# A change to a kernel

A Trainium2 kernel in raw Bass. Each change is traced through the code before it is run; then its result is given, and at the end why.

## The inputs

From the reference program:

~~~python
kernel_name = 'mk_vit_tower_cls_d1_tok_img256_r4_bac19c'
~~~

The reference program's inputs, by name, type and shape:

~~~text
x: float32 [8, 64, 128, 64]
cls_tok: float32 [1, 1, 64]
L0_tok_W: float32 [64, 1152]
L0_attn_WQ: float32 [64, 64]
L0_attn_WK: float32 [64, 64]
L0_attn_WV: float32 [64, 64]
L0_ffn_Wr: float32 [64, 8]
L0_ffn_br: float32 [8]
L0_ffn_W1: float32 [8, 64, 64]
L0_ffn_b1: float32 [8, 64]
L0_ffn_g1: float32 [8, 64]
L0_ffn_be1: float32 [8, 64]
L0_ffn_m1: float32 [8, 64]
L0_ffn_v1: float32 [8, 64]
L0_ffn_W2: float32 [8, 64, 64]
L0_ffn_b2: float32 [8, 64]
L0_ffn_g2: float32 [8, 64]
L0_ffn_be2: float32 [8, 64]
L0_ffn_m2: float32 [8, 64]
L0_ffn_v2: float32 [8, 64]
L0_ffn_Wo: float32 [8, 64, 64]
L0_ffn_bo: float32 [8, 64]
~~~

## The kernel

This version passes the check below. Parts that the changes do not touch are left out, as marked.

~~~python
from contextlib import ExitStack
import numpy as np
import concourse.bass as bass
from concourse import mybir
F32 = mybir.dt.float32
F32R = mybir.dt.float32r
ALU = mybir.AluOpType
ACT = mybir.ActivationFunctionType
AX = mybir.AxisListType.X
NB, C, T, V = 8, 64, 128, 64
D = 64
NTOK = 16
PATCH = 16
STEP = 8
S = V * NTOK
NT = S // 128
NF = PATCH // 2 + 1
NRI = 2 * NF
EVEN, ODD = (NF + 1) // 2, NF // 2
NEXP, NPAIR = 8, 4
CH = 512
QG = 4
SCALE = 1.0 / np.sqrt(D)
EPS_SUM = 1e-9
EPS_LN = 1e-5
EPS_BN = 1e-3
def dft_table():
    p = np.arange(PATCH)[:, None]
    f = np.arange(NF)[None, :]
    re = np.cos(2 * np.pi * p * f / PATCH) / np.sqrt(PATCH)
    im = -np.sin(2 * np.pi * p * f / PATCH) / np.sqrt(PATCH)
    im[:, [0, NF - 1]] = 0.0
    co = np.stack([re, im], 1)
    order = [(i, g) for i in range(2) for g in range(0, NF, 2)] + [(i, g) for i in range(2) for g in range(1, NF, 2)]
    flat = np.stack([co[:, i, g] for i, g in order], 1)
    out = np.zeros((128, 5, NRI))
    for half in range(2):
        for r in range(4):
            out[64 * half:64 * half + 64, r] = flat[4 * half + r]
    pad = flat[STEP:].sum(0)
    pad[2 * EVEN:] *= -1
    out[64:, 4] = pad
    return out.reshape(128, 5 * NRI).astype(np.float32)
def tower(nc, x, cls_tok, tok_W, WQ, WK, WV, Wr, br, W1, b1, g1, be1, m1, v1,
          W2, b2, g2, be2, m2, v2, Wo, bo, ident_in, dft_in, out):
    ctx = ExitStack()
    def sb(name, shape, dt=F32):
        return ctx.enter_context(nc.sbuf_tensor(name, shape, dt))
    def pb(name, shape, dt=F32):
        return ctx.enter_context(nc.psum_tensor(name, shape, dt))
    def sem(name):
        return ctx.enter_context(nc.semaphore(name))
    with ctx:
        XW = sb("XW", [128, NPAIR * (S + 128)])
        X1 = sb("X1", [128, 4096])
        X = [x_[:, 0:4096].rearrange("p (j r v) -> p j r v", j=16, r=4) for x_ in (XW, X1)]
        WB = XW[:, 0:4096].rearrange("p (e s) -> p e s", e=NEXP)
        Z = sb("Z", [128, S])
        Zv = Z[:, 0:CH].rearrange("p (v n) -> p v n", n=NTOK)
        H = sb("H", [128, NB, NT * D])
# ... lines 61 to 63 left out
        prod = sb("prod", [128, NT, 2, D])
        xc2 = sb("xc2", [128, NT, D])
        e232 = sb("e232", [128, NT, D])
        facc = sb("facc", [128, 1, CH])
        eT = [sb(f"eT{i}", [128, CH]) for i in range(2)]
        G = [sb(f"G{i}", [128, S]) for i in range(2)]
        EP = sb("EP", [128, 3, S])
        PT = [sb(f"PT{g}", [128, 4 * (g + 1), CH]) for g in range(2)]
        UT = sb("UT", [128, CH])
# ... lines 73 to 77 left out
              for h_ in (sb("h1", [128, 2 * NPAIR * CH])[:, :], X1[:, :])]
        t2b = sb("t2b", [128, NPAIR, CH])
        ident = sb("ident", [128, 128])
        dft = sb("dft", [128, 5, NRI])
        Wef = sb("Wef", [128, 5, 2, D])
        A32 = sb("A32", [128, 2, D])
        AT32 = sb("AT32", [64, D])
        qkv = sb("qkv", [64, 3, D])
        WVT = sb("WVT", [128, D])
        e0B = sb("e0B", [128, D])
        c0B = sb("c0B", [128, D])
        c1B = sb("c1B", [128, D])
        e0T = sb("e0T", [64, 128])
        ag = sb("ag", [128, 2, D])
        agT = sb("agT", [128, 4])
        v0B = sb("v0B", [128, D])
        w00 = sb("w00", [128, 1])
# ... lines 95 to 103 left out
        bnr = sb("bnr", [10 * NPAIR, 128])
# ... lines 105 to 131 left out
        Hs = H[:, 2:8, :].rearrange("p b n -> p (b n)")
        dgs, s2B = Hs[:, 0:CH], Hs[:, CH:CH + NPAIR * D]
        EPs = EP[:, :, :].rearrange("p a n -> p (a n)")
        Wraw = EPs[0:64, 768:768 + NRI * C].rearrange("p (g c) -> p g c", c=C)
        WTe = EPs[:, 1920:1920 + 640].rearrange("p (d g) -> p d g", d=D)
        WTo = EPs[:, 2560:2560 + 512].rearrange("p (d g) -> p d g", d=D)
        prE = prod[:, :, :, :].rearrange("p a b c -> p (a b c)")[:, 0:640].rearrange("p (d g) -> p d g", d=D)
        prO = Z[:, 0:512].rearrange("p (d g) -> p d g", d=D)
        sumE = e232[:, 0:5, :]
        sumO = xc2[:, 0:5, :]
        wT = EPs[0:NEXP, 0:9 * 128]
        gx = [EPs[:, 1152:2176].rearrange("p (t n) -> p t n", t=NT), prod[:, :, :, :].rearrange("p t s d -> p t (s d)")]
# ... lines 144 to 148 left out
        Sp = [pb(f"Sp{i}", [128, 2 * CH]) for i in range(2)]
        PTp = [pb(f"PTp{i}", [128, CH]) for i in range(2)]
        MM = pb("MM", [128, 2 * CH])
        M0, M1 = MM[:, 0:CH], MM[:, CH:2 * CH]
        L1p = [[Sp[i][:, CH * c:CH * c + CH] for c in range(2)] for i in range(2)]
        L2p = [PTp[0], PTp[1]]
        ld_first, ld_w, ld_ffn, ld_bn, st_cls = (
            sem(n) for n in "ld_first ld_w ld_ffn ld_bn st_cls".split())
        ld_x = [sem(f"ld_x{q}") for q in range(2)]
        wt_copied, evn_mul, evn_sum, odd_mul, odd_sum = (
            sem(n) for n in "wt_copied evn_mul evn_sum odd_mul odd_sum".split())
        y_ready, z_done, zt_ready, h_done = (
            sem(n) for n in "y_ready z_done zt_ready h_done".split())
        n1_sum, n1_mean, n1_cent, n1_sq, n1_ss, n1_var, n1_rstd = (
# ... lines 163 to 184 left out
        once = {
# ... lines 186 to 189 left out
                bn_row bn_neg bn_neg bn_c2 bn_c2
                k_exp k_sq k_eTc q_cmc q_exp q_bcc q_bcc q_bcc q_bcc q_wTc q_wTc
                c_h1 c_h1 c_h1 c_h1 c_y""".split(),
            "dve_steps": """c_sum c_mean c_cent wef_done wef_done c_ss c_e0 c_w00p c_w00
                k_max k_max2 k_neg k_p0 k_tot k_rc k_a0 k_sum k_mean k_cent k_ss k_e2
                bn_bo q_lga q_lgb q_mx q_sub q_sum q_rc q_w q_gx q_gx q_gx q_gx q_wbc c_t""".split(),
            "pe_steps": """wraw_T wraw_T wraw_T bn_T a_ready c_e0T c_vec bn_rows k_r0T k_eT q_lf q_lg
                q_bc q_bc q_bc q_bc q_wT q_wb c_l1 c_l2 c_l3 c_tr""".split(),
        }
        pool_steps, act_steps, dve_steps, pe_steps = (sem(engine) for engine in once)
        def nth(step, n):
            engine, = (steps for steps in once.values() if step in steps)
            return [0, *(place + 1 for place, name in enumerate(engine) if name == step)][max(n, 0)]
        def up_to_last(batches):
            return min(batches, NB) if isinstance(batches, int) else batches
        def at(value):
            return max(value, 0) if isinstance(value, int) else value
        def bc(ap, n):
            return ap.unsqueeze(2).to_broadcast([ap.shape[0], ap.shape[1], n])
        def bct(ap, n):
            return ap.unsqueeze(1).to_broadcast([ap.shape[0], n, ap.shape[1]])
        def Hb(b, t0=0, n=NT):
            return H[:, bass.ds(b, 1), t0 * D:(t0 + n) * D].rearrange("p a (t d) -> p (a t) d", d=D)
        def chunks(t):
            if t < QG:
                return [(t, 0, t + 1)]
            return [(QG + 2 * (t - QG), 0, QG), (QG + 2 * (t - QG) + 1, QG, t - QG + 1)]
        NCH = 12
        def place(t):
            return 2 * (t % QG) + t // QG
        block = ctx.enter_context(nc.Block())
        @block.sync
        def _(sp):
            sp.dma_start(Wraw, tok_W.rearrange("d (g c) -> d g c", c=C)).then_inc(ld_first, 16)
            sp.dma_start(dft[:, :, :], dft_in.rearrange("p (r g) -> p r g", r=5)).then_inc(ld_first, 16)
            sp.dma_start(ident[:, :], ident_in).then_inc(ld_first, 16)
            for n, src in enumerate((WQ, WK, WV)):
                sp.dma_start(qkv[:, n, :], src).then_inc(ld_w, 16)
            sp.dma_start(c0B[:, :], cls_tok[0, :, :].to_broadcast([128, D])).then_inc(ld_w, 16)
            for n, src in enumerate((g1, g2, v1, v2, b1, b2, m1, m2, be1, be2)):
                sp.dma_start(bnr[NPAIR * n:NPAIR * n + NPAIR, :], src.rearrange("(a s) k -> a (s k)", s=2)).then_inc(ld_bn, 16)
            def load_x(b, q):
                sp.wait_ge(y_ready, at(b - 1))
                for half in range(2):
                    src = x[bass.ds(b, 1), :, :, :].rearrange("a c (j h r) v -> (a c) j h (r v)", h=2, r=4)
                    sp.dma_start(X[q][64 * half:64 * half + 64, :, :, :].rearrange("p j r v -> p j (r v)"),
                                 src[:, :, half, :]).then_inc(ld_x[q], 16)
            load_x(0, 0)
            load_x(1, 1)
            for half in range(2):
                sp.dma_start(W1f[64 * half:64 * half + 64, :].rearrange("p (e h) -> p e h", e=NEXP),
                               W1.rearrange("e d h -> d e h")).then_inc(ld_ffn, 16)
            for half in range(2):
                sp.dma_start(W2f[64 * half:64 * half + 64, :, :],
                               W2.rearrange("(a s) h k -> s h a k", s=2)[half, :, :, :]).then_inc(ld_ffn, 16)
            for half in range(2):
                sp.dma_start(Wof[64 * half:64 * half + 64, :, :], Wo.rearrange("e h k -> h e k")).then_inc(ld_ffn, 16)
            sp.wait_ge(pool_steps, nth("wr_z", 1))
            for c in range(2):
                sp.dma_start(WrB[64 * c:64 * c + 64, NEXP * c:NEXP * c + NEXP], Wr).then_inc(ld_ffn, 16)
            sp.dma_start(bo_s[:, :], bo).then_inc(ld_ffn, 16)
            sp.dma_start(brB[:, :], br.rearrange("(a e) -> a e", a=1).to_broadcast([128, NEXP])).then_inc(ld_ffn, 16)
            with sp.Fori(1, NB // 2) as j:
                load_x(2 * j, 0)
                load_x(2 * j + 1, 1)
            def store(k, b, c):
                sp.wait_ge(o_done, at(k + 2))
                dst = out[bass.ds(b, 1), 1 + CH * c:1 + CH * (c + 1), :].rearrange("a (t p) d -> p (a t) d", p=128)
                sp.dma_start(dst, O32[c][:, :, :]).then_inc(st_half[c], 16)
            sp.wait_ge(o_done, 1)
            sp.dma_start(out[:, 0, :], Oc[:, :]).then_inc(st_cls, 16)
            with sp.Fori(0, NB) as b:
                store(2 * b, b, 0)
                store(2 * b + 1, b, 1)
            sp.wait_ge(st_half[0], at(16 * NB))
            sp.wait_ge(st_half[1], at(16 * NB))
            sp.wait_ge(st_cls, 16)
        @block.gpsimd
        def _(pool):
# ... lines 269 to 272 left out
            pool.memset(cst[:, 8:16], -0.5).then_inc(pool_steps, 1)
            pool.memset(agT[:, :], 0.0).then_inc(pool_steps, 1)
            pool.memset(WrB[:, :], 0.0).then_inc(pool_steps, 1)
            pool.memset(facc[:, :, :], 0.0).then_inc(facc_done, 1)
            pool.wait_ge(ld_first, 48)
            pool.wait_ge(wt_copied, 3)
            for r in range(5):
                pool.wait_ge(odd_sum, at(r))
                pool.tensor_tensor(prO, WTo, bct(dft[:, r, 2 * EVEN:NRI], D), ALU.mult).then_inc(odd_mul, 1)
            pool.wait_ge(dve_steps, nth("c_ss", 1))
            pool.tensor_scalar(st[:, 2, 0:1], st[:, 1, 0:1], 1.0 / D, EPS_LN, ALU.mult, ALU.add).then_inc(pool_steps, 1)
            pool.wait_ge(pool_steps, nth("c_var", 1))
            pool.wait_ge(pool_steps, nth("const_set", 1))
# ... lines 286 to 310 left out
            def tri(b, t):
                pool.wait_ge(exp_done, at(8 * b + t + 1))
                pool.sem_inc(passed_pool)
                blk_ = EP[:, t % 2, 128 * t:128 * t + 128]
                pool.affine_select(out=blk_, in_=blk_, compare_op=ALU.is_ge, fill=0.0, base=0,
                                   pattern=[[-1, 128]], channel_multiplier=1).then_inc(tri_done, 1)
# ... lines 317 to 336 left out
            def feat_sum(b):
                pool.wait_ge(e2t_done, at(b + 1))
                pool.sem_inc(passed_pool)
                pool.wait_ge(facc_done, at(b + 1))
                pool.sem_inc(passed_pool)
                pool.tensor_tensor(facc[:, :, :], facc[:, :, :], E2T[:, bass.ds(b, 1), :], ALU.add).then_inc(facc_done, 1)
# ... lines 343 to 369 left out
            def class_h():
                pool.wait_ge(dve_steps, nth("k_a0", 1))
                pool.tensor_tensor(ccx[:, :], v0B[0:8, :], clsS[:, 6:7].to_broadcast([8, D]), ALU.mult).then_inc(pool_steps, 1)
                pool.wait_ge(pool_steps, nth("k_h1", 1))
                pool.tensor_tensor(h2c[:, :], ccx[:, :], c0B[0:8, :], ALU.add).then_inc(pool_steps, 1)
            def class_rstd():
                pool.wait_ge(dve_steps, nth("k_ss", 1))
                pool.tensor_scalar(clsS[:, 10:11], clsS[:, 9:10], 1.0 / D, EPS_LN, ALU.mult, ALU.add).then_inc(pool_steps, 1)
                pool.wait_ge(pool_steps, nth("k_var", 1))
                pool.tensor_tensor(clsS[:, 11:12], clsS[:, 10:11], cst[0:8, 8:9], ALU.pow).then_inc(pool_steps, 1)
# ... lines 380 to 387 left out
            def resid(b, c):
                hb = Hb(b, QG * c, QG)
                pool.tensor_tensor(hb, hb, wob[:, QG * c:QG * c + QG, :], ALU.add).then_inc(hw_done, 1)
# ... lines 391 to 396 left out
        def _(act):
            def copy(dst, src):
                return act.activation(dst, src, ACT.Copy)
            for n in range(3):
                act.wait_ge(pe_steps, nth("wraw_T", n + 1))
                if n < 2:
                    src = Sp[n][:, 0:CH] if n == 0 else Sp[1][:, 0:CH]
                if n == 0:
                    copy(WTe[:, :, 0:5], Sp[0][:, 0:5 * D].rearrange("p (g d) -> p d g", d=D)).then_inc(wt_copied, 1)
                elif n == 1:
                    copy(WTe[:, :, 5:10], Sp[0][:, CH:CH + 5 * D].rearrange("p (g d) -> p d g", d=D)).then_inc(wt_copied, 1)
                else:
                    copy(WTo, Sp[1][:, 0:8 * D].rearrange("p (g d) -> p d g", d=D)).then_inc(wt_copied, 1)
            act.wait_ge(pe_steps, nth("a_ready", 1))
            for i in range(2):
                copy(A32[:, i, :], M1[:, 0:D]).then_inc(act_steps, 1)
            copy(AT32[:, :], M1[0:64, D:2 * D]).then_inc(act_steps, 1)
            copy(WVT[:, :], M1[:, 2 * D:3 * D]).then_inc(act_steps, 1)
            copy(bn[:, :, :, :], M1[:, 320:360].rearrange("p (n l a) -> p n l a", n=5, l=2)).then_inc(act_steps, 1)
            act.wait_ge(dve_steps, nth("c_cent", 1))
            act.activation(e0B[:, :], c1B[:, :], ACT.Square).then_inc(act_steps, 1)
            act.wait_ge(pe_steps, nth("c_e0T", 1))
            copy(e0T[:, :], M1[0:64, 3 * D:3 * D + 128]).then_inc(act_steps, 1)
            act.wait_ge(pe_steps, nth("c_vec", 1))
            copy(ag[:, :, :], M1[:, 0:2 * D].rearrange("p (a d) -> p a d", a=2)).then_inc(act_steps, 1)
            copy(v0B[:, :], M1[:, 2 * D:3 * D]).then_inc(act_steps, 1)
            act.wait_ge(pool_steps, nth("ag_z", 1))
            for c in range(2):
                copy(agT[64 * c:64 * c + 64, 2 * c:2 * c + 2], M1[64 * c:64 * c + 64, 384:386]).then_inc(act_steps, 1)
            def z_copy(b):
                act.wait_ge(y_ready, at(b + 1))
                act.wait_ge(zt_ready, at(b))
                copy(Zv, M0[:, :].rearrange("p (n v) -> p v n", n=NTOK)).then_inc(z_done, 1)
            def h_copy(b):
                act.wait_ge(zt_ready, at(b + 1))
                copy(Hb(b).rearrange("p (c i) d -> p c i d", c=2), M0[:, :].rearrange("p (i c d) -> p c i d", c=2, d=D))\
                    .then_inc(h_done, 1)
            def ln1_sq(b, q):
                act.wait_ge(n1_cent, at(b + 1))
                act.activation(sq[:, :, :], xc[:, :, :], ACT.Square).then_inc(n1_sq, 1)
            def et_copy(b, q):
                act.wait_ge(et_ready, at(b + 1))
                copy(eT[q][:, :], M1[:, :]).then_inc(et_done, 1)
            def g_copy(b, q):
                act.wait_ge(g_ready, at(b + 1))
                copy(G[q][:, CH:S], PTp[0][:, :]).then_inc(g1_done, 1)
                copy(G[q][:, 0:CH], M1[:, :]).then_inc(g0_done, 1)
            def expo(b, q, t):
                act.wait_ge(negm_done, at(8 * b + t + 1))
                act.wait_ge(p_done, at(8 * b + t - 1))
                n = 128 * (t + 1)
                act.activation(EP[:, t % 2, 0:n], Sp[t % 2][:, 0:n], ACT.Exp, bias=negm[q][:, t:t + 1],
                               scale=SCALE).then_inc(exp_done, 1)
# ... lines 450 to 457 left out
            def u_copy(b, g):
                act.wait_ge(u_ready, at(2 * b + g + 1))
                act.wait_ge(o_ready, at(2 * b + g))
                copy(UT[:, :], M1[:, :]).then_inc(u_done, 1)
            def class_exp(b, g):
                act.wait_ge(p0_arg, at(2 * b + g + 1))
                act.activation(pz[:, 1, :], pz[:, 0, :], ACT.Exp).then_inc(p0_exp, 1)
            def ln2_sq(b):
                act.wait_ge(n2_cent, at(b + 1))
                act.wait_ge(e2t_ready, at(b))
                act.activation(e232[:, :, :], xc2[:, :, :], ACT.Square).then_inc(n2_sq, 1)
            def e2t_copy(b):
                act.wait_ge(e2t_ready, at(b + 1))
                copy(E2T[:, bass.ds(b, 1), :], M1[:, :].unsqueeze(1)).then_inc(e2t_done, 1)
            z_copy(0)
            h_copy(0)
            ln1_sq(0, 0)
            act.wait_ge(pe_steps, nth("bn_rows", 1))
            copy(s2B, PTp[0][:, 0:NPAIR * D]).then_inc(act_steps, 1)
            act.wait_ge(pool_steps, nth("bn_c2z", 1))
            for s, c2 in enumerate((PTp[0][:, 256:260], PTp[1][:, 256:260])):
# ... lines 479 to 523 left out
            def h1_pair(b, p):
                for c in range(2):
                    act.wait_ge(l1_ready, at(8 * b + 2 * p + c + 1))
                    act.wait_ge(l2_ready, at(8 * (b - 1) + 2 * p - 6))
                    act.activation(h1[b % 2][:, c, p, :], L1p[p % 2][c], ACT.Relu, bias=c1[:, p:p + 1],
                                   scale=s1[:, p:p + 1]).then_inc(h1_done, 1)
# ... lines 530 to 562 left out
            def y_copy(b, c):
                act.wait_ge(l3_ready, at(4 * b + 4))
                act.wait_ge(tr_ready, at(2 * b + c - 1))
                copy(yT[c][:, :], (M0, M1)[c][:, :]).then_inc(y_done, 1)
# ... lines 567 to 586 left out
            y_copy(NB - 1, 1)
        @block.vector
        def _(dve):
            dve.wait_ge(ld_first, 48)
            dve.wait_ge(ld_w, 64)
            dve.reduce_sum(st[:, 0, 0:1], c0B[:, :], AX).then_inc(dve_steps, 1)
            dve.wait_ge(dve_steps, nth("c_sum", 1))
            dve.tensor_scalar(st[:, 0, 0:1], st[:, 0, 0:1], -1.0 / D, None, ALU.mult).then_inc(dve_steps, 1)
            dve.wait_ge(dve_steps, nth("c_mean", 1))
            dve.tensor_scalar(c1B[:, :], c0B[:, :], st[:, 0, 0:1], None, ALU.add).then_inc(dve_steps, 1)
            dve.wait_ge(wt_copied, 2)
            for r in range(5):
                dve.wait_ge(evn_sum, at(r))
                dve.tensor_tensor(prE, WTe, bct(dft[:, r, 0:2 * EVEN], D), ALU.mult).then_inc(evn_mul, 1)
                dve.wait_ge(evn_mul, at(r + 1))
                dve.reduce_sum(sumE[:, r, :], prE, AX).then_inc(evn_sum, 1)
                dve.wait_ge(odd_mul, at(r + 1))
                dve.reduce_sum(sumO[:, r, :], prO, AX).then_inc(odd_sum, 1)
            dve.wait_ge(evn_sum, 5)
            dve.wait_ge(odd_sum, 5)
            dve.tensor_tensor(Wef[:, :, 0, :], sumE, sumO, ALU.add).then_inc(dve_steps, 1)
            dve.tensor_tensor(Wef[:, :, 1, :], sumE, sumO, ALU.subtract).then_inc(dve_steps, 1)
            dve.wait_ge(act_steps, nth("c_sq", 1))
            dve.reduce_sum(st[:, 1, 0:1], e0B[:, :], AX).then_inc(dve_steps, 1)
            dve.wait_ge(pool_steps, nth("c_rstd", 1))
            dve.tensor_scalar(e0B[:, :], c1B[:, :], st[:, 3, 0:1], None, ALU.mult).then_inc(dve_steps, 1)
            dve.wait_ge(act_steps, nth("c_vecc", 2))
            dve.wait_ge(dve_steps, nth("c_e0", 1))
            dve.tensor_tensor(c1B[:, :], e0B[:, :], ag[:, 1, :], ALU.mult).then_inc(dve_steps, 1)
            dve.wait_ge(dve_steps, nth("c_w00p", 1))
            dve.reduce_sum(w00[:, :], c1B[:, :], AX).then_inc(dve_steps, 1)
            def ln1_centre(b):
                dve.wait_ge(h_done, at(b + 1))
                dve.sem_inc(passed_dve)
                dve.reduce_sum(st[:, 0, :], Hb(b), AX).then_inc(n1_sum, 1)
                dve.wait_ge(n1_sum, at(b + 1))
                dve.tensor_scalar(st[:, 0, :], st[:, 0, :], -1.0 / D, None, ALU.mult).then_inc(n1_mean, 1)
                dve.wait_ge(n1_mean, at(b + 1))
                dve.tensor_tensor(xc[:, :, :], Hb(b), bc(st[:, 0, :], D), ALU.add).then_inc(n1_cent, 1)
            def ln1_ss(b, q):
                dve.wait_ge(n1_sq, at(b + 1))
                dve.reduce_sum(st[:, 1, :], sq[:, :, :], AX).then_inc(n1_ss, 1)
            def ln1_e(b, q):
                dve.wait_ge(n1_rstd, at(b + 1))
                dve.wait_ge(u_ready, at(2 * (b - 1)))
                dve.tensor_tensor(e32[q][:, :, :].rearrange("p (i c) d -> p c i d", c=2),
                                  xc[:, :, :].rearrange("p (c i) d -> p c i d", c=2),
                                  st[:, 3, :].rearrange("p (c i) -> p c i", c=2).unsqueeze(3).to_broadcast([128, 2, QG, D]),
                                  ALU.mult).then_inc(e_done, 1)
            def ln1_sr(b, q):
                dve.wait_ge(sr_ready, at(b + 1))
                dve.tensor_copy(sr[q][:, :, :], Sp[0][:, 0:2 * NT].rearrange("p (t s) -> p t s", s=2)).then_inc(sr_done, 1)
                dve.wait_ge(sr_done, at(b + 1))
                dve.reduce_max(r0max[:, bass.ds(b, 1)], sr[q][:, :, 1], AX).then_inc(r0_done, 1)
            def smax(b, q, t):
                dve.wait_ge(s_ready, at(8 * b + t + 1))
                dve.reduce_max(rmax[:, t:t + 1], Sp[t % 2][:, :], AX).then_inc(max_done, 1)
                dve.wait_ge(max_done, at(8 * b + t + 1))
                dve.tensor_scalar(negm[q][:, t:t + 1], rmax[:, t:t + 1], sr[q][:, place(t), 0:1], -SCALE,
                                  ALU.max, ALU.mult).then_inc(negm_done, 1)
# ... lines 647 to 653 left out
            def class_arg(b, q, g):
                ts = slice(QG * g, QG * g + QG)
                dve.wait_ge(pv_done, at(2 * b + g))
                dve.scalar_tensor_tensor(out=pz[:, 0, :], in0=sr[q][:, g:NT:2, 0], scalar=SCALE, in1=negm[q][:, ts],
                                         op0=ALU.mult, op1=ALU.add).then_inc(p0_arg, 1)
# ... lines 659 to 671 left out
            def o_norm(b, g):
                dve.wait_ge(o_ready, at(2 * b + g + 1))
                dve.wait_ge(h2_done, at(2 * b + g))
                dve.tensor_tensor(ot[:, :, :], M1[:, 0:QG * D].rearrange("p (t d) -> p t d", d=D), bc(pz[:, 3, :], D),
                                  ALU.mult).then_inc(ot_done, 1)
# ... lines 677 to 684 left out
            def ln2_ss(b):
                dve.wait_ge(n2_sq, at(b + 1))
                dve.reduce_sum(st2[:, 1, :], e232[:, :, :], AX).then_inc(n2_ss, 1)
            def ln2_e(b):
                dve.wait_ge(n2_rstd, at(b + 1))
                dve.tensor_tensor(e2tok, xc2[:, :, :].rearrange("p (c i) d -> p c i d", c=2),
                                  st2[:, 3, :].rearrange("p (c i) -> p c i", c=2).unsqueeze(3).to_broadcast([128, 2, QG, D]),
                                  ALU.mult).then_inc(e2_done, 1)
            ln1_centre(0)
            ln1_ss(0, 0)
            ln1_e(0, 0)
            ln1_sr(0, 0)
            smax(0, 0, 0)
            def class_max():
                dve.wait_ge(pe_steps, nth("k_r0T", 1))
                dve.reduce_max(clsS[:, 0:1], M0[0:8, 0:128], AX).then_inc(dve_steps, 1)
                dve.wait_ge(dve_steps, nth("k_max", 1))
                dve.tensor_scalar(clsS[:, 1:2], clsS[:, 0:1], w00[0:8, 0:1], -SCALE, ALU.max, ALU.mult).then_inc(dve_steps, 1)
                dve.wait_ge(dve_steps, nth("k_max2", 1))
                dve.scalar_tensor_tensor(out=clsS[:, 2:3], in0=w00[0:8, 0:1], scalar=SCALE, in1=clsS[:, 1:2],
                                         op0=ALU.mult, op1=ALU.add).then_inc(dve_steps, 1)
# ... lines 706 to 722 left out
            def class_ss():
                dve.wait_ge(act_steps, nth("k_sq", 1))
                dve.reduce_sum(clsS[:, 9:10], e2c[:, :], AX).then_inc(dve_steps, 1)
# ... lines 726 to 803 left out
            def spread(i):
                for s in range(2):
                    w_ = gw9[:, 0:NT, 2 * i + s].rearrange("p (j c) -> p j c", c=2).unsqueeze(3).to_broadcast([128, QG, 2, D])
                    ins = dve.tensor_copy(gx[i % 2][:, QG * s:QG * s + QG, :].rearrange("p j (c d) -> p j c d", c=2), w_)
                ins.then_inc(dve_steps, 1)
# ... lines 809 to 857 left out
        @block.tensor
        def _(pe):
            ON = dict(start=True, stop=True)
            pe.wait_ge(ld_first, 48)
            order = [NF * i + g for i in range(2) for g in range(0, NF, 2)] + [NF * i + g for i in range(2) for g in range(1, NF, 2)]
            for n, gidx in enumerate(order):
                bank, c0 = (Sp[0], D * n) if n < 5 else (Sp[0], CH + D * (n - 5)) if n < 10 else (Sp[1], D * (n - 10))
                for row in (0, 64):
                    ins = pe.matmul(bank[row:row + 64, c0:c0 + D], Wraw[:, gidx, :], ident[0:64, 0:64], **ON)
                if n in (4, 9, 17):
                    ins.then_inc(pe_steps, 1)
            pe.wait_ge(ld_w, 64)
            pe.wait_ge(ld_bn, 160)
            pe.transpose(M1[:, 320:360], bnr[:, :], ident[0:40, 0:40]).then_inc(pe_steps, 1)
            pe.matmul(M1[0:64, D:2 * D], qkv[:, 1, :], qkv[:, 0, :], **ON)
            for row in (0, 64):
                pe.matmul(M1[row:row + 64, 0:D], qkv[:, 0, :], qkv[:, 1, :], **ON)
                ins = pe.matmul(M1[row:row + 64, 2 * D:3 * D], qkv[:, 2, :], ident[0:64, 0:64], **ON)
            ins.then_inc(pe_steps, 1)
            def y_piece(b, q, n):
                if n == 0:
                    pe.wait_ge(ld_x[q], at(16 * b + 32 - 16 * q))
                    pe.wait_ge(h_done, at(b))
                for c in range(2):
                    vs = slice(32 * c, 32 * c + 32)
                    if n < 4:
                        pe.matmul(M0[64 * c:64 * c + 64, :], Wef[:, n, 0, :], X[q][:, :, n, vs],
                                  start=(n == 0), stop=False, skip_group_check=True)
                    else:
                        pe.matmul(M0[64 * c:64 * c + 64, 0:CH - 32], Wef[:, n - 4, 1, :], X[q][:, 1:16, n - 4, vs],
                                  start=False, stop=False, skip_group_check=True)
                if n == 7:
                    for c in range(2):
                        ins = pe.matmul(M0[64 * c:64 * c + 64, CH - 32:CH], Wef[:, 4, 1, :], X[q][:, 15, 3, 32 * c:32 * c + 32],
                                        start=False, stop=True, skip_group_check=True)
                    ins.then_inc(y_ready, 1)
            def z_turn(b):
                pe.wait_ge(z_done, at(b + 1))
                for i in range(QG):
                    ins = pe.transpose(M0[:, 128 * i:128 * i + 128], Z[:, 128 * i:128 * i + 128], ident[:, :])
                ins.then_inc(zt_ready, 1)
            def e_turn(b, q):
                pe.wait_ge(e_done, at(b + 1))
                pe.wait_ge(ot_done, at(2 * (b - 1)))
                for i in range(QG):
                    ins = pe.transpose(M1[:, 128 * i:128 * i + 128], e32[q][:, 2 * i:2 * i + 2, :], ident[:, :])
                ins.then_inc(et_ready, 1)
# ... lines 905 to 911 left out
            def sr_turn(b, q):
                pe.wait_ge(p_done, at(8 * b - 1))
                for i in range(QG):
                    ins = pe.matmul(Sp[0][:, 4 * i:4 * i + 4], eT[q][:, 128 * i:128 * i + 128], agT[:, :], **ON)
                ins.then_inc(sr_ready, 1)
# ... lines 917 to 958 left out
            def e2_turn(b):
                pe.wait_ge(e2_done, at(b + 1))
                for i in range(QG):
                    ins = pe.transpose(M1[:, 128 * i:128 * i + 128], e232[:, 2 * i:2 * i + 2, :], ident[:, :])
                ins.then_inc(e2t_ready, 1)
            pe.wait_ge(dve_steps, nth("wef_done", 2))
            for n in range(4):
                y_piece(0, 0, n)
            pe.wait_ge(dve_steps, nth("c_e0", 1))
            pe.wait_ge(act_steps, nth("bn_Tc", 1))
            pe.transpose(M1[0:64, 3 * D:3 * D + 128], e0B[:, :], ident[:, :]).then_inc(pe_steps, 1)
            pe.wait_ge(act_steps, nth("c_e0Tc", 1))
            pe.matmul(M1[:, 0:D], e0T[:, :], AT32[:, :], **ON)
            pe.matmul(M1[:, D:2 * D], e0T[:, :], A32[0:64, 0, :], **ON)
            for c in range(2):
                pe.matmul(M1[64 * c:64 * c + 64, 384:385], AT32[:, :], e0T[:, 0:1], **ON)
            pe.matmul(M1[:, 385:386], A32[0:64, :, :], e0T[:, 0:1], **ON)
            pe.matmul(M1[:, 2 * D:3 * D], e0T[:, :], WVT[0:64, :], **ON).then_inc(pe_steps, 1)
            for n in range(4, 8):
                y_piece(0, 0, n)
            z_turn(0)
            pe.wait_ge(pool_steps, nth("bn_diag", 1))
            for s in range(2):
                pe.matmul(PTp[0][64 * s:64 * s + 64, 0:NPAIR * D], onesf[:, 0:64],
# ... lines 983 to 986 left out
                    ins = pe.matmul(PTp[s][64 * c:64 * c + 64, 256:260], ident[rows, rows], bn_c[rows, 1, :], **ON)
            ins.then_inc(pe_steps, 1)
            for n in range(8):
                y_piece(1, 1, n)
            pe.wait_ge(act_steps, nth("c_vecc", 2))
            pe.wait_ge(act_steps, nth("c_ag", 2))
            e_turn(0, 0)
# ... lines 994 to 1077 left out
            def turn_out(b, c):
                pe.wait_ge(y_done, at(2 * b + c + 1))
                for i in range(QG):
                    ins = pe.transpose((M0, M1)[c][:, 128 * i:128 * i + 128], yT[c][:, 128 * i:128 * i + 128], ident[:, :])
                ins.then_inc(tr_ready, 1)
# ... lines 1083 to 1186 left out
_INS = ['x', 'cls_tok', 'L0_tok_W', 'L0_attn_WQ', 'L0_attn_WK', 'L0_attn_WV', 'L0_ffn_Wr', 'L0_ffn_br', 'L0_ffn_W1',
        'L0_ffn_b1', 'L0_ffn_g1', 'L0_ffn_be1', 'L0_ffn_m1', 'L0_ffn_v1', 'L0_ffn_W2', 'L0_ffn_b2', 'L0_ffn_g2',
        'L0_ffn_be2', 'L0_ffn_m2', 'L0_ffn_v2', 'L0_ffn_Wo', 'L0_ffn_bo']
_OUTS = [((NB, S + 1, D), 'float32')]
def kernel(**inputs):
# ... lines 1192 to 1201 left out
    for name, a in arrays.items():
        args.append(nc.dram_tensor(name, a.shape, _mybir.dt.from_np(a.dtype), kind="ExternalInput").ap())
    for i, (shape, dtype) in enumerate(_OUTS):
        dt = _mybir.dt.from_np(_np.dtype(dtype))
        args.append(nc.dram_tensor(f"out_{i}_dram", shape, dt, kind="ExternalOutput").ap())
# ... lines 1207 to 1211 left out
~~~

## The check

Each version is built for the chip and then run in the instruction-level simulator with its race detector on. The run must end, and the outputs must be finite and agree with the reference within bounds. A version can fail by a data race, a semaphore race, a deadlock, NaN or inf, wrong values, a read of memory that it has not written, or a refusal by the build. The simulator fills memory that was never written with NaN and refuses most reads of bytes that still belong to an earlier tile.

## Change 1, to the kernel above

~~~diff
--- before.py
+++ after.py
@@ -16,7 +16,8 @@
 NT = S // 128
 NF = PATCH // 2 + 1
 NRI = 2 * NF
-EVEN, ODD = (NF + 1) // 2, NF // 2
+NANG = 34
+PADF = (0, 1, 3, 5, 7)
 NEXP, NPAIR = 8, 4
 CH = 512
 QG = 4
@@ -25,22 +26,14 @@
 EPS_LN = 1e-5
 EPS_BN = 1e-3
 def dft_table():
-    p = np.arange(PATCH)[:, None]
-    f = np.arange(NF)[None, :]
-    re = np.cos(2 * np.pi * p * f / PATCH) / np.sqrt(PATCH)
-    im = -np.sin(2 * np.pi * p * f / PATCH) / np.sqrt(PATCH)
-    im[:, [0, NF - 1]] = 0.0
-    co = np.stack([re, im], 1)
-    order = [(i, g) for i in range(2) for g in range(0, NF, 2)] + [(i, g) for i in range(2) for g in range(1, NF, 2)]
-    flat = np.stack([co[:, i, g] for i, g in order], 1)
-    out = np.zeros((128, 5, NRI))
-    for half in range(2):
-        for r in range(4):
-            out[64 * half:64 * half + 64, r] = flat[4 * half + r]
-    pad = flat[STEP:].sum(0)
-    pad[2 * EVEN:] *= -1
-    out[64:, 4] = pad
-    return out.reshape(128, 5 * NRI).astype(np.float32)
+    circle = np.exp(-2j * np.pi * np.arange(PATCH) / PATCH) / np.sqrt(PATCH)
+    circle = np.where(np.abs(circle.real) < 1e-9, 0.0, circle.real) + 1j * np.where(np.abs(circle.imag) < 1e-9, 0.0, circle.imag)
+    turns = [circle[a % PATCH] for a in range(NANG)]
+    pads = [sum(circle[(p * f) % PATCH] for p in range(STEP)) for f in PADF]
+    co = np.array(turns + pads)
+    out = np.zeros((128, NANG + len(PADF)))
+    out[:64], out[64:] = co.real, co.imag
+    return out.astype(np.float32)
 def tower(nc, x, cls_tok, tok_W, WQ, WK, WV, Wr, br, W1, b1, g1, be1, m1, v1,
           W2, b2, g2, be2, m2, v2, Wo, bo, ident_in, dft_in, out):
     ctx = ExitStack()
@@ -78,7 +71,8 @@
               for h_ in (sb("h1", [128, 2 * NPAIR * CH])[:, :], X1[:, :])]
         t2b = sb("t2b", [128, NPAIR, CH])
         ident = sb("ident", [128, 128])
-        dft = sb("dft", [128, 5, NRI])
+        dft = sb("dft", [128, NANG + len(PADF)])
+        eye2 = sb("eye2", [128, D])
         Wef = sb("Wef", [128, 5, 2, D])
         A32 = sb("A32", [128, 2, D])
         AT32 = sb("AT32", [64, D])
@@ -132,12 +126,8 @@
         Hs = H[:, 2:8, :].rearrange("p b n -> p (b n)")
         dgs, s2B = Hs[:, 0:CH], Hs[:, CH:CH + NPAIR * D]
         EPs = EP[:, :, :].rearrange("p a n -> p (a n)")
-        Wraw = EPs[0:64, 768:768 + NRI * C].rearrange("p (g c) -> p g c", c=C)
-        WTe = EPs[:, 1920:1920 + 640].rearrange("p (d g) -> p d g", d=D)
-        WTo = EPs[:, 2560:2560 + 512].rearrange("p (d g) -> p d g", d=D)
-        prE = prod[:, :, :, :].rearrange("p a b c -> p (a b c)")[:, 0:640].rearrange("p (d g) -> p d g", d=D)
-        prO = Z[:, 0:512].rearrange("p (d g) -> p d g", d=D)
-        sumE = e232[:, 0:5, :]
+        Wraw = EPs[:, 2496:2496 + NF * C].rearrange("p (f c) -> p f c", c=C)
+        turn = EPs[:, 0:2496].rearrange("p (a d) -> p a d", d=D)
         sumO = xc2[:, 0:5, :]
         wT = EPs[0:NEXP, 0:9 * 128]
         gx = [EPs[:, 1152:2176].rearrange("p (t n) -> p t n", t=NT), prod[:, :, :, :].rearrange("p t s d -> p t (s d)")]
@@ -152,11 +142,12 @@
         M0, M1 = MM[:, 0:CH], MM[:, CH:2 * CH]
         L1p = [[Sp[i][:, CH * c:CH * c + CH] for c in range(2)] for i in range(2)]
         L2p = [PTp[0], PTp[1]]
-        ld_first, ld_w, ld_ffn, ld_bn, st_cls = (
-            sem(n) for n in "ld_first ld_w ld_ffn ld_bn st_cls".split())
+        ld_first, ld_w0, ld_w, ld_ffn, ld_bn, st_cls = (
+            sem(n) for n in "ld_first ld_w0 ld_w ld_ffn ld_bn st_cls".split())
         ld_x = [sem(f"ld_x{q}") for q in range(2)]
-        wt_copied, evn_mul, evn_sum, odd_mul, odd_sum = (
-            sem(n) for n in "wt_copied evn_mul evn_sum odd_mul odd_sum".split())
+        ld_xa = [sem(f"ld_xa{q}") for q in range(2)]
+        eye2_done, turn_low, turn_high, turn_pad, wodd_ready, wevn_ready, odd_done = (
+            sem(n) for n in "eye2_done turn_low turn_high turn_pad wodd_ready wevn_ready odd_done".split())
         y_ready, z_done, zt_ready, h_done = (
             sem(n) for n in "y_ready z_done zt_ready h_done".split())
         n1_sum, n1_mean, n1_cent, n1_sq, n1_ss, n1_var, n1_rstd = (
@@ -190,10 +181,10 @@
                 bn_row bn_neg bn_neg bn_c2 bn_c2
                 k_exp k_sq k_eTc q_cmc q_exp q_bcc q_bcc q_bcc q_bcc q_wTc q_wTc
                 c_h1 c_h1 c_h1 c_h1 c_y""".split(),
-            "dve_steps": """c_sum c_mean c_cent wef_done wef_done c_ss c_e0 c_w00p c_w00
+            "dve_steps": """c_sum c_mean c_cent wef_done wef_done wef_done c_ss c_e0 c_w00p c_w00
                 k_max k_max2 k_neg k_p0 k_tot k_rc k_a0 k_sum k_mean k_cent k_ss k_e2
                 bn_bo q_lga q_lgb q_mx q_sub q_sum q_rc q_w q_gx q_gx q_gx q_gx q_wbc c_t""".split(),
-            "pe_steps": """wraw_T wraw_T wraw_T bn_T a_ready c_e0T c_vec bn_rows k_r0T k_eT q_lf q_lg
+            "pe_steps": """bn_T a_ready c_e0T c_vec bn_rows k_r0T k_eT q_lf q_lg
                 q_bc q_bc q_bc q_bc q_wT q_wb c_l1 c_l2 c_l3 c_tr""".split(),
         }
         pool_steps, act_steps, dve_steps, pe_steps = (sem(engine) for engine in once)
@@ -220,22 +211,24 @@
         block = ctx.enter_context(nc.Block())
         @block.sync
         def _(sp):
-            sp.dma_start(Wraw, tok_W.rearrange("d (g c) -> d g c", c=C)).then_inc(ld_first, 16)
-            sp.dma_start(dft[:, :, :], dft_in.rearrange("p (r g) -> p r g", r=5)).then_inc(ld_first, 16)
             sp.dma_start(ident[:, :], ident_in).then_inc(ld_first, 16)
-            for n, src in enumerate((WQ, WK, WV)):
-                sp.dma_start(qkv[:, n, :], src).then_inc(ld_w, 16)
-            sp.dma_start(c0B[:, :], cls_tok[0, :, :].to_broadcast([128, D])).then_inc(ld_w, 16)
-            for n, src in enumerate((g1, g2, v1, v2, b1, b2, m1, m2, be1, be2)):
-                sp.dma_start(bnr[NPAIR * n:NPAIR * n + NPAIR, :], src.rearrange("(a s) k -> a (s k)", s=2)).then_inc(ld_bn, 16)
+            for i in range(2):
+                sp.dma_start(Wraw[64 * i:64 * i + 64, :, :],
+                             tok_W[:, NF * C * i:NF * C * (i + 1)].rearrange("d (f c) -> d f c", c=C)).then_inc(ld_w0, 16)
+            def load_first(b):
+                src = x[b, :, :, :].rearrange("c (j h r) v -> c j h (r v)", h=2, r=4)
+                for js, done in ((slice(0, 9), ld_xa[b]), (slice(9, 16), ld_x[b])):
+                    for half in range(2):
+                        sp.dma_start(X[b][64 * half:64 * half + 64, js, :, :].rearrange("p j r v -> p j (r v)"),
+                                     src[:, js, half, :]).then_inc(done, 16)
             def load_x(b, q):
                 sp.wait_ge(y_ready, at(b - 1))
                 for half in range(2):
                     src = x[bass.ds(b, 1), :, :, :].rearrange("a c (j h r) v -> (a c) j h (r v)", h=2, r=4)
                     sp.dma_start(X[q][64 * half:64 * half + 64, :, :, :].rearrange("p j r v -> p j (r v)"),
                                  src[:, :, half, :]).then_inc(ld_x[q], 16)
-            load_x(0, 0)
-            load_x(1, 1)
+            load_first(0)
+            load_first(1)
             for half in range(2):
                 sp.dma_start(W1f[64 * half:64 * half + 64, :].rearrange("p (e h) -> p e h", e=NEXP),
                                W1.rearrange("e d h -> d e h")).then_inc(ld_ffn, 16)
@@ -274,11 +267,9 @@
             pool.memset(agT[:, :], 0.0).then_inc(pool_steps, 1)
             pool.memset(WrB[:, :], 0.0).then_inc(pool_steps, 1)
             pool.memset(facc[:, :, :], 0.0).then_inc(facc_done, 1)
-            pool.wait_ge(ld_first, 48)
-            pool.wait_ge(wt_copied, 3)
-            for r in range(5):
-                pool.wait_ge(odd_sum, at(r))
-                pool.tensor_tensor(prO, WTo, bct(dft[:, r, 2 * EVEN:NRI], D), ALU.mult).then_inc(odd_mul, 1)
+            pool.wait_ge(ld_first, 32)
+            pool.wait_ge(eye2_done, 1)
+            pool.tensor_tensor(turn[:, 22:NANG, :], bct(eye2[:, :], NANG - 22), bc(dft[:, 22:NANG], D), ALU.mult).then_inc(turn_high, 1)
             pool.wait_ge(dve_steps, nth("c_ss", 1))
             pool.tensor_scalar(st[:, 2, 0:1], st[:, 1, 0:1], 1.0 / D, EPS_LN, ALU.mult, ALU.add).then_inc(pool_steps, 1)
             pool.wait_ge(pool_steps, nth("c_var", 1))
@@ -397,16 +388,15 @@
         def _(act):
             def copy(dst, src):
                 return act.activation(dst, src, ACT.Copy)
-            for n in range(3):
-                act.wait_ge(pe_steps, nth("wraw_T", n + 1))
-                if n < 2:
-                    src = Sp[n][:, 0:CH] if n == 0 else Sp[1][:, 0:CH]
-                if n == 0:
-                    copy(WTe[:, :, 0:5], Sp[0][:, 0:5 * D].rearrange("p (g d) -> p d g", d=D)).then_inc(wt_copied, 1)
-                elif n == 1:
-                    copy(WTe[:, :, 5:10], Sp[0][:, CH:CH + 5 * D].rearrange("p (g d) -> p d g", d=D)).then_inc(wt_copied, 1)
-                else:
-                    copy(WTo, Sp[1][:, 0:8 * D].rearrange("p (g d) -> p d g", d=D)).then_inc(wt_copied, 1)
+            act.dma_start(dft[:, :], dft_in).then_inc(ld_first, 16)
+            for n, src in enumerate((WQ, WK, WV)):
+                act.dma_start(qkv[:, n, :], src).then_inc(ld_w, 16)
+            act.dma_start(c0B[:, :], cls_tok[0, :, :].to_broadcast([128, D])).then_inc(ld_w, 16)
+            for n, src in enumerate((g1, g2, v1, v2, b1, b2, m1, m2, be1, be2)):
+                act.dma_start(bnr[NPAIR * n:NPAIR * n + NPAIR, :], src.rearrange("(a s) k -> a (s k)", s=2)).then_inc(ld_bn, 16)
+            act.wait_ge(wodd_ready, 1)
+            copy(sumO[:, 0:4, :], Sp[0][:, 0:4 * D].rearrange("p (r d) -> p r d", d=D)).then_inc(odd_done, 1)
+            copy(sumO[64:128, 4, :], Sp[0][64:128, 4 * D:5 * D]).then_inc(odd_done, 1)
             act.wait_ge(pe_steps, nth("a_ready", 1))
             for i in range(2):
                 copy(A32[:, i, :], M1[:, 0:D]).then_inc(act_steps, 1)
@@ -587,25 +577,24 @@
             y_copy(NB - 1, 1)
         @block.vector
         def _(dve):
-            dve.wait_ge(ld_first, 48)
+            dve.wait_ge(ld_first, 32)
+            dve.tensor_tensor(eye2[:, :], ident[:, 0:D], ident[:, D:2 * D], ALU.add).then_inc(eye2_done, 1)
+            dve.wait_ge(eye2_done, 1)
+            dve.tensor_tensor(turn[:, 0:22, :], bct(eye2[:, :], 22), bc(dft[:, 0:22], D), ALU.mult).then_inc(turn_low, 1)
+            dve.tensor_tensor(turn[:, NANG:NANG + 5, :], bct(eye2[:, :], 5), bc(dft[:, NANG:NANG + 5], D),
+                              ALU.mult).then_inc(turn_pad, 1)
             dve.wait_ge(ld_w, 64)
             dve.reduce_sum(st[:, 0, 0:1], c0B[:, :], AX).then_inc(dve_steps, 1)
             dve.wait_ge(dve_steps, nth("c_sum", 1))
             dve.tensor_scalar(st[:, 0, 0:1], st[:, 0, 0:1], -1.0 / D, None, ALU.mult).then_inc(dve_steps, 1)
             dve.wait_ge(dve_steps, nth("c_mean", 1))
             dve.tensor_scalar(c1B[:, :], c0B[:, :], st[:, 0, 0:1], None, ALU.add).then_inc(dve_steps, 1)
-            dve.wait_ge(wt_copied, 2)
-            for r in range(5):
-                dve.wait_ge(evn_sum, at(r))
-                dve.tensor_tensor(prE, WTe, bct(dft[:, r, 0:2 * EVEN], D), ALU.mult).then_inc(evn_mul, 1)
-                dve.wait_ge(evn_mul, at(r + 1))
-                dve.reduce_sum(sumE[:, r, :], prE, AX).then_inc(evn_sum, 1)
-                dve.wait_ge(odd_mul, at(r + 1))
-                dve.reduce_sum(sumO[:, r, :], prO, AX).then_inc(odd_sum, 1)
-            dve.wait_ge(evn_sum, 5)
-            dve.wait_ge(odd_sum, 5)
-            dve.tensor_tensor(Wef[:, :, 0, :], sumE, sumO, ALU.add).then_inc(dve_steps, 1)
-            dve.tensor_tensor(Wef[:, :, 1, :], sumE, sumO, ALU.subtract).then_inc(dve_steps, 1)
+            dve.wait_ge(wevn_ready, 1)
+            dve.wait_ge(odd_done, 2)
+            sumE = Sp[0][:, CH:CH + 5 * D].rearrange("p (r d) -> p r d", d=D)
+            dve.tensor_tensor(Wef[:, 0:4, 0, :], sumE[:, 0:4, :], sumO[:, 0:4, :], ALU.add).then_inc(dve_steps, 1)
+            dve.tensor_tensor(Wef[:, 0:4, 1, :], sumE[:, 0:4, :], sumO[:, 0:4, :], ALU.subtract).then_inc(dve_steps, 1)
+            dve.tensor_tensor(Wef[64:128, 4, 1, :], sumE[64:128, 4, :], sumO[64:128, 4, :], ALU.subtract).then_inc(dve_steps, 1)
             dve.wait_ge(act_steps, nth("c_sq", 1))
             dve.reduce_sum(st[:, 1, 0:1], e0B[:, :], AX).then_inc(dve_steps, 1)
             dve.wait_ge(pool_steps, nth("c_rstd", 1))
@@ -858,14 +847,27 @@
         @block.tensor
         def _(pe):
             ON = dict(start=True, stop=True)
-            pe.wait_ge(ld_first, 48)
-            order = [NF * i + g for i in range(2) for g in range(0, NF, 2)] + [NF * i + g for i in range(2) for g in range(1, NF, 2)]
-            for n, gidx in enumerate(order):
-                bank, c0 = (Sp[0], D * n) if n < 5 else (Sp[0], CH + D * (n - 5)) if n < 10 else (Sp[1], D * (n - 10))
-                for row in (0, 64):
-                    ins = pe.matmul(bank[row:row + 64, c0:c0 + D], Wraw[:, gidx, :], ident[0:64, 0:64], **ON)
-                if n in (4, 9, 17):
-                    ins.then_inc(pe_steps, 1)
+            def fold(c0, freqs):
+                for f in freqs:
+                    if f == 7:
+                        pe.wait_ge(turn_high, 1)
+                    for half in range(2):
+                        a = (4 * half * f) % PATCH
+                        ang = turn[:, a:a + 3 * f + 1:f, :] if f else bct(turn[:, 0, :], 4)
+                        pe.matmul(Sp[0][64 * half:64 * half + 64, c0:c0 + 4 * D], Wraw[:, f, :], ang,
+                                  start=(f == freqs[0]), stop=(f == freqs[-1]), skip_group_check=True)
+            def fold_pad(c0, freqs):
+                for f in freqs:
+                    ins = pe.matmul(Sp[0][64:128, c0 + 4 * D:c0 + 5 * D], Wraw[:, f, :], turn[:, NANG + PADF.index(f), :],
+                                    start=(f == freqs[0]), stop=(f == freqs[-1]), skip_group_check=True)
+                return ins
+            pe.wait_ge(ld_w0, 32)
+            pe.wait_ge(turn_low, 1)
+            fold(0, (1, 3, 5, 7))
+            pe.wait_ge(turn_pad, 1)
+            fold_pad(0, (1, 3, 5, 7)).then_inc(wodd_ready, 1)
+            fold(CH, (0, 2, 4, 6, 8))
+            fold_pad(CH, (0,)).then_inc(wevn_ready, 1)
             pe.wait_ge(ld_w, 64)
             pe.wait_ge(ld_bn, 160)
             pe.transpose(M1[:, 320:360], bnr[:, :], ident[0:40, 0:40]).then_inc(pe_steps, 1)
@@ -874,6 +876,29 @@
                 pe.matmul(M1[row:row + 64, 0:D], qkv[:, 0, :], qkv[:, 1, :], **ON)
                 ins = pe.matmul(M1[row:row + 64, 2 * D:3 * D], qkv[:, 2, :], ident[0:64, 0:64], **ON)
             ins.then_inc(pe_steps, 1)
+            def y_part(b, n, j0):
+                if n == 0 and j0 == 0:
+                    pe.wait_ge(ld_xa[b], 32)
+                    pe.wait_ge(h_done, at(b))
+                if n == 0 and j0 == 8:
+                    pe.wait_ge(ld_x[b], 32)
+                for c in range(2):
+                    vs = slice(32 * c, 32 * c + 32)
+                    rows = slice(64 * c, 64 * c + 64)
+                    if n < 4:
+                        pe.matmul(M0[rows, 32 * j0:32 * j0 + 256], Wef[:, n, 0, :], X[b][:, j0:j0 + 8, n, vs],
+                                  start=(n == 0), stop=False, skip_group_check=True)
+                    else:
+                        j1 = min(j0 + 9, 16)
+                        pe.matmul(M0[rows, 32 * j0:32 * (j1 - 1)], Wef[:, n - 4, 1, :], X[b][:, j0 + 1:j1, n - 4, vs],
+                                  start=False, stop=(n == 7 and j0 == 0), skip_group_check=True)
+                if n == 7 and j0 == 8:
+                    y_pad(b).then_inc(y_ready, 1)
+            def y_pad(q):
+                for c in range(2):
+                    ins = pe.matmul(M0[64 * c:64 * c + 64, CH - 32:CH], Wef[64:128, 4, 1, :], X[q][64:128, 15, 3, 32 * c:32 * c + 32],
+                                    start=False, stop=True, skip_group_check=True)
+                return ins
             def y_piece(b, q, n):
                 if n == 0:
                     pe.wait_ge(ld_x[q], at(16 * b + 32 - 16 * q))
@@ -887,10 +912,7 @@
                         pe.matmul(M0[64 * c:64 * c + 64, 0:CH - 32], Wef[:, n - 4, 1, :], X[q][:, 1:16, n - 4, vs],
                                   start=False, stop=False, skip_group_check=True)
                 if n == 7:
-                    for c in range(2):
-                        ins = pe.matmul(M0[64 * c:64 * c + 64, CH - 32:CH], Wef[:, 4, 1, :], X[q][:, 15, 3, 32 * c:32 * c + 32],
-                                        start=False, stop=True, skip_group_check=True)
-                    ins.then_inc(y_ready, 1)
+                    y_pad(q).then_inc(y_ready, 1)
             def z_turn(b):
                 pe.wait_ge(z_done, at(b + 1))
                 for i in range(QG):
@@ -961,9 +983,12 @@
                 for i in range(QG):
                     ins = pe.transpose(M1[:, 128 * i:128 * i + 128], e232[:, 2 * i:2 * i + 2, :], ident[:, :])
                 ins.then_inc(e2t_ready, 1)
-            pe.wait_ge(dve_steps, nth("wef_done", 2))
-            for n in range(4):
-                y_piece(0, 0, n)
+            pe.wait_ge(dve_steps, nth("wef_done", 3))
+            for n in range(8):
+                y_part(0, n, 0)
+            for n in range(8):
+                y_part(0, n, 8)
+            z_turn(0)
             pe.wait_ge(dve_steps, nth("c_e0", 1))
             pe.wait_ge(act_steps, nth("bn_Tc", 1))
             pe.transpose(M1[0:64, 3 * D:3 * D + 128], e0B[:, :], ident[:, :]).then_inc(pe_steps, 1)
@@ -974,9 +999,6 @@
                 pe.matmul(M1[64 * c:64 * c + 64, 384:385], AT32[:, :], e0T[:, 0:1], **ON)
             pe.matmul(M1[:, 385:386], A32[0:64, :, :], e0T[:, 0:1], **ON)
             pe.matmul(M1[:, 2 * D:3 * D], e0T[:, :], WVT[0:64, :], **ON).then_inc(pe_steps, 1)
-            for n in range(4, 8):
-                y_piece(0, 0, n)
-            z_turn(0)
             pe.wait_ge(pool_steps, nth("bn_diag", 1))
             for s in range(2):
                 pe.matmul(PTp[0][64 * s:64 * s + 64, 0:NPAIR * D], onesf[:, 0:64],
@@ -987,7 +1009,9 @@
                     ins = pe.matmul(PTp[s][64 * c:64 * c + 64, 256:260], ident[rows, rows], bn_c[rows, 1, :], **ON)
             ins.then_inc(pe_steps, 1)
             for n in range(8):
-                y_piece(1, 1, n)
+                y_part(1, n, 0)
+            for n in range(8):
+                y_part(1, n, 8)
             pe.wait_ge(act_steps, nth("c_vecc", 2))
             pe.wait_ge(act_steps, nth("c_ag", 2))
             e_turn(0, 0)
~~~

### Trace

1. The hunks in order.
   - Constants: `NANG = 34` and `PADF` replace EVEN/ODD.
   - `dft_table` becomes a [128, 39] table, with the real part in rows 0-63 and the imaginary part in rows 64-127.
   - SBUF: `dft` is [128, 39] and `eye2` [128, 64] is new. `Wraw` is EPs columns 2496:3072 on 128 partitions and `turn` is EPs 0:2496. WTe, WTo, prE, prO and the SBUF sumE go.
   - Semaphores: ld_w0, ld_xa, eye2_done, turn_low/high/pad, wodd_ready, wevn_ready and odd_done arrive. wt_copied, evn_* and odd_mul/odd_sum go.
   - Step lists: three `wef_done`; `wraw_T` is dropped from pe_steps.
   - sync: new loads and `load_first`. gpsimd: `turn[:, 22:34]`.
   - scalar: takes several DMAs and copies sumO out of Sp[0].
   - vector: eye2, turn, Wef. tensor: fold, fold_pad, y_part, y_pad.
   - PE order: y_part(0) whole and `z_turn(0)` now stand before the c_e0T transpose. Batch 1 uses y_part too.

2. Does the table fit its views? 39·64 = 2496, and 9·64 = 576 ends at 3072 = 3·1024, the width of EP. In `fold`, half 1 starts at a = 4f mod 16. f = 1 gives 4..7, f = 3 gives 12..21, f = 5 gives 4..19, and f = 7 gives 12, 19, 26, 33. The largest index is 33, so 34 angles suffice. Angles up to 21 come under `turn_low`. f = 7 waits `turn_high`, and f = 6 (8..26) and f = 8 (0..24) come after it on the PE. `fold_pad` follows `pe.wait_ge(turn_pad, 1)`. All bytes have a writer before their reader.

3. Are the values the same? Contracting 128 rows gives W_re·cos/4 − W_im·sin/4. Imaginary parts at f = 0 and f = 8 vanish through the sine, as the old zeroing did. The old pad was a sum over p = 8..15 with the odd part negated. For odd f that equals the sum over p = 0..7; for even f the two sums are equal, and zero except at f = 0. `sumE - sumO` therefore keeps its meaning.

4. Could a `start` flag destroy a partial sum? In bank 0 of Sp[0], fold(0) finishes f = 7 before fold_pad starts in columns 256:320. The Trainium skill (PSUM) says first_mm clears bits over bank × quadrants and leaves the data, and nothing more is added to columns 0:256. In M0, y_part with j0 = 8 and n = 0 starts again after j0 = 0 ended at n = 7. Columns 256:512 then get their bits set, so y_pad at 480:512 accumulates. No sum is lost.

5. Loads: y_part at j0 = 0 reads j = 0..7 and 1..8, covered by `slice(0, 9)` and ld_xa = 32. At j0 = 8, j1 = 16 gives 7·32 = 224 columns, 256:480, after ld_x = 32. Later, y_piece(2, 0) waits 64, and load_first's 32 plus load_x's 32 make 64; for b = 3, q = 1 the value is 48 + 32 − 16 = 64 too. ld_first reaches 32 only when both its DMAs, one per queue, have landed. The counts agree.

6. Operand legality and order. Wef takes one PSUM input (Sp[0] bank 1) and one SBUF input; the gpsimd multiply touches SBUF only. y_pad has both operands on partitions 64:128. ACT reads bank 0 after wodd_ready while the PE writes bank 1, so no bank is shared at once. Wef[0:64, 4] and Wef[:, 4, 0] stay unwritten, but the only reader of slot 4 is `Wef[64:128, 4, 1, :]`. Nothing unwritten is read here.

7. Does the moved `z_turn(0)` still have its partner? New pe_steps numbering: bn_T = 1, a_ready = 2, c_e0T = 3, c_vec = 4. PE order is:
   - fold and fold_pad, which use their own semaphores;
   - bnr transpose (pe_steps 1) and the qkv matmuls (pe_steps 2);
   - `pe.wait_ge(dve_steps, nth("wef_done", 3))`, then sixteen y_part calls, with y_ready = 1;
   - `z_turn(0)`: `pe.wait_ge(z_done, at(b + 1))`, which is z_done ≥ 1;
   - only then `pe.transpose(M1[0:64, 3 * D:3 * D + 128], e0B...).then_inc(pe_steps, 1)`, which would make 3.

8. Who raises z_done? The printed increment is in z_copy on ACT: `copy(Zv, M0...).then_inc(z_done, 1)`. ACT's program order: the DMAs; sumO copies; `act.wait_ge(pe_steps, nth("a_ready", 1))` and its copies; `act.wait_ge(dve_steps, nth("c_cent", 1))` and the square; then `act.wait_ge(pe_steps, nth("c_e0T", 1))`, i.e. pe_steps ≥ 3; then e0T, the c_vec wait (4), ag, v0B, agT. Only after the helper definitions does `z_copy(0)` stand. The diff moves none of this from the `a_ready` wait on.

9. Might an earlier call of z_copy exist? It is defined after the agT copies, and the lines from the c_e0T wait to its definition are printed, so no call can precede the wait. Before the change, the PE issued c_e0T and c_vec between pieces 3 and 4 of y, ahead of z_turn(0), so ACT could pass.

10. Run by hand: pe_steps stands at 2 and the PE waits z_done ≥ 1. ACT waits pe_steps ≥ 3. Its later z_copy(0) is what the PE needs, and the PE's later transpose is what ACT needs. The PE's instructions come from one stream, so a blocked wait holds the transpose. The cycle closes on every schedule.

11. Do the others reach this point? DVE gets c_sq from ACT (after c_cent, before the blocked wait), c_rstd from the pool, writes c_e0, then blocks on `act.wait_ge`-side work through `nth("c_vecc", 2)`. wef_done precedes all that, so the PE does arrive at z_turn(0). Neither DVE nor the pool increments pe_steps in printed code.

12. Correction to the wording of step 11: the blocked DVE line is `dve.wait_ge(act_steps, nth("c_vecc", 2))`, a wait of the vector engine; the conclusion is unchanged.

13. Weighing: the table, folding, PSUM flags, loads and counts close. Left-out parts (mask, score, block and others) do not bear on the cycle, since the deciding lines are printed. The forecast is a hang between the PE's `z_turn(0)` and ACT's wait for c_e0T, certain on every schedule, with no race found ahead of it.

Verdict before the run: it deadlocks (chance of passing: 3 in 100).

### Result

The version deadlocked.

~~~text
DeadlockException: Deadlock detected!
simulate(): machine quiescent with 19 timeline(s) still parked — deadlock:
  core 0 I-1515: parked on SemWait { wait: SyncWait { sync_type: semaphore, id: 184, ant_name: Some("act_steps"), wait_mode: sem_ge_imm, wait_value: Some(9), wait_reg: None }, receive_overhead_ns: 11 }
  core 0 I-176: parked on SemWait { wait: SyncWait { sync_type: semaphore, id: 184, ant_name: Some("act_steps"), wait_mode: sem_ge_imm, wait_value: Some(12), wait_reg: None }, receive_overhead_ns: 35 }
  core 0 I-2539: parked on SemWait { wait: SyncWait { sync_type: semaphore, id: 118, ant_name: Some("z_done"), wait_mode: sem_ge_imm, wait_value: Some(1), wait_reg: None }, receive_overhead_ns: 29 }
  core 0 I-4448: parked on SemWait { wait: SyncWait { sync_type: semaphore, id: 117, ant_name: Some("y_ready"), wait_mode: sem_ge_reg, wait_value: None, wait_reg: Some("SP_tmp_79") }, receive_overhead_ns: 0 }
  core 0 I-586: parked on SemWait { wait: SyncWait { sync_type: semaphore, id: 186, ant_name: Some("pe_steps"), wait_mode: sem_ge_imm, wait_value: Some(3), wait_reg: None }, receive_overhead_ns: 8 }
[cut]
~~~

## Trying a fix

Steps 7 to 10 found it: I-2539 is the PE in `z_turn(0)`, wanting z_done 1; I-586 is ACT, wanting pe_steps 3, the later `c_e0T` transpose. Moving `z_turn(0)` behind the `c_vec` matmul raises pe_steps to 4 first.

~~~diff
--- before.py
+++ after.py
@@ -989,5 +989,4 @@
             for n in range(8):
                 y_part(0, n, 8)
-            z_turn(0)
             pe.wait_ge(dve_steps, nth("c_e0", 1))
             pe.wait_ge(act_steps, nth("bn_Tc", 1))
@@ -1000,4 +999,5 @@
             pe.matmul(M1[:, 385:386], A32[0:64, :, :], e0T[:, 0:1], **ON)
             pe.matmul(M1[:, 2 * D:3 * D], e0T[:, :], WVT[0:64, :], **ON).then_inc(pe_steps, 1)
+            z_turn(0)
             pe.wait_ge(pool_steps, nth("bn_diag", 1))
             for s in range(2):
~~~

ACT passes its waits for pe_steps 3 and 4, reaches `z_copy(0)` and raises z_done, while y_ready is already 1. The transpose and matmuls between write only M1, so M0 keeps the finished y sum, and `z_turn(0)` again stands before the bn_diag wait, as in the passing kernel. No count or tile changes. The remaining risk is a race or wrong value in the new folding or loads that the early hang hid. Chance of passing: 86 in 100.

The patched version passed the check.

The pass bears out the cycle and the patched order in the simulator, though not on a chip, where the patched version was not run. The move cures the fault. It gives up one part of the change, the early place of `z_turn(0)`, and keeps the whole of `y_part(0, ...)` ahead of the e0B transpose. ACT's `z_copy(0)`, put before its c_e0T wait, is another place to mend.

## Why change 1 failed

The deciding rule comes from the code: each stream takes its waits in program order. In the passing kernel the PE issued the e0B transpose and the c_vec matmuls between y pieces 3 and 4, before `z_turn(0)`, so ACT could pass. On a chip the two waits of the failing version never end, which the Trainium skill on debugging hangs lists as unsatisfiable semaphore waits.

The trace in hindsight. Steps 7 to 10 decided it, and they hold on printed lines. Step 12 had already corrected the wording of step 11. Recounting agrees: 34 angles with index 33 the largest, 2496 + 576 = 3072, and ld_x at 64 for b = 2 and b = 3. Step 11's c_rstd increment from the pool and step 6's claim of a single reader of `Wef` slot 4 reach into left-out lines, and the cycle needs neither. The deadlock stopped the run before most of the kernel. The patch moves one call and leaves the folding, flags and load counts of steps 2 to 6 as they were, so the pass of the patched version bears on them too, in the simulator only.

To carry over. When a call that waits on another engine is moved earlier in one stream, list the increments it overtakes, and check that the line which releases the moved call does not need any of them first, through an earlier wait of its own engine or through a third engine.
